# A change to a kernel

A Trainium2 kernel in Tile for eight cores. Each change is traced through the code before it is run; then its result is given, and at the end why.

## The inputs

From the reference program:

~~~python
kernel_name = 'mk_adj_resnorm_d1_adj_r2_a13a8f'
_drawn_inputs = setup_float32
def setup_float32(seed: int=0):
    np.random.seed(seed)
    _w = jnp.asarray
    def _rec_inputs():
        import jax
        import jax.numpy as jnp
        _gk = jax.random.key(0)
        x = -0.0001538 + 1 * jax.random.normal(jax.random.fold_in(_gk, 1), (128, 128, 384), jnp.float32)
        _a = jax.random.bernoulli(jax.random.fold_in(_gk, 2), 0.0625, (128, 128, 128))
        _a = jnp.logical_or(_a, jnp.swapaxes(_a, -1, -2))
        _a = jnp.logical_or(_a, jnp.eye(128, dtype=bool))
        _af = _a.astype(jnp.float32)
        _af = _af * jax.random.uniform(jax.random.fold_in(_gk, 3), (128, 128, 128), jnp.float32, 0.05, 4.42607)
        adj = _af
        return (x, adj)
    x, adj = _rec_inputs()
    def _L0_gnn_setup():
        import jax, jax.numpy as jnp
        import numpy as np
        NUM_HEADS = 12
        HIDDEN = 384
        HEAD = HIDDEN // NUM_HEADS
        SCALE = HIDDEN ** (-0.5)
        key = jax.random.key(0)
        ks = jax.random.split(key, 8)
        B, N = (16, 256)
        std = HIDDEN ** (-0.5)
        return {'x': jax.random.normal(ks[0], (B, N, HIDDEN), dtype=jnp.float32), 'encoding_bias': jax.random.normal(ks[1], (B, N, N), dtype=jnp.float32), 'Wq': jax.random.normal(ks[2], (HIDDEN, HIDDEN), dtype=jnp.float32) * std, 'Wk': jax.random.normal(ks[3], (HIDDEN, HIDDEN), dtype=jnp.float32) * std, 'Wv': jax.random.normal(ks[4], (HIDDEN, HIDDEN), dtype=jnp.float32) * std, 'bv': jax.random.normal(ks[5], (HIDDEN,), dtype=jnp.float32) * 0.01, 'Wo': jax.random.normal(ks[6], (HIDDEN, HIDDEN), dtype=jnp.float32) * std, 'bo': jax.random.normal(ks[7], (HIDDEN,), dtype=jnp.float32) * 0.01}
    _L0_gnn_all = _L0_gnn_setup()
    _L0_gnn_in = {k: v for k, v in _L0_gnn_all.items() if k in ('Wq', 'Wk', 'Wv', 'bv', 'Wo', 'bo')}
    del _L0_gnn_all
    return {'x': x, 'adj': adj, 'L0_gnn_Wq': _L0_gnn_in['Wq'], 'L0_gnn_Wk': _L0_gnn_in['Wk'], 'L0_gnn_Wv': _L0_gnn_in['Wv'], 'L0_gnn_bv': _L0_gnn_in['bv'], 'L0_gnn_Wo': _L0_gnn_in['Wo'], 'L0_gnn_bo': _L0_gnn_in['bo']}
def setup_float32(seed=0):
    import zlib
    import numpy as np
    out = dict(_drawn_inputs(seed))
    spreads = {}
    factors = {'L0_gnn_bv': 5.273, 'L0_gnn_bo': 5.82}
    for name, (base, spread) in spreads.items():
        noise = np.random.default_rng([zlib.crc32(name.encode()), seed]).standard_normal(out[name].shape)
        drawn = base * np.exp(spread * noise) if base else spread * noise
        out[name] = jnp.asarray(drawn.astype(out[name].dtype))
    for name, factor in factors.items():
        out[name] = (out[name] * factor).astype(out[name].dtype)
    return out
def setup_inputs():
    return {k: jnp.asarray(v).astype(jnp.bfloat16) for k, v in setup_float32(0).items()}
~~~

## The kernel

This version passes the check below.

~~~python
from contextlib import ExitStack
from concourse import bass, mybir
from concourse.libnrt import (
    PhysicalAddress,
    get_dma_mask_from_physical,
    logical_to_physical_core_id,
)
from concourse.masks import make_identity
BF = mybir.dt.bfloat16
F32 = mybir.dt.float32
ACT = mybir.ActivationFunctionType
ALU = mybir.AluOpType
ENG = mybir.EngineType
NB = 16
GROUPS = (1, 2, 3, 4, 4, 2)
BUFS = 3
GMAX = max(GROUPS)
NG = len(GROUPS)
START = [sum(GROUPS[:g]) for g in range(NG)]
WHERE = [(g, i) for g in range(NG) for i in range(GROUPS[g])]
H = 12
D = 32
C = 384
N = 128
SCALE = C ** (-0.5)
EPS = 1e-5
CHUNKS = [(1, 0, 128)] * 15 + [(1, 0, 64), (0, 64, 128)]
LAST = [sum(c[0] for c in CHUNKS[: k + 1]) - 1 for k in range(len(CHUNKS))]
ARMS = 256
RLO, RHI, ALIM = 1e-30, 1e15, 30.0
WARM = 6
def input_shard_spec():
    return {}
def _send_plan(arm):
    node = arm.node_id_4 if hasattr(arm, "node_id_4") else arm.pa.node_id
    first = arm.logical - arm.logical % 8
    rank = arm.logical % 8
    src = arm.pa.phys
    dst = logical_to_physical_core_id(first, node & 1, trn_type="TRN2")
    return rank, PhysicalAddress.from_phys(dst), get_dma_mask_from_physical(src % 128, dst)
PRIO = dict(
    xt=-2.87, xe=-2.81, ea=-9.12, qk=-1.46, qe=10.99, pv=0.66,
    ve=8.8, S=-8.65, exp=11.3, P=-0.04, PV=-6.39, on=-12.06,
    pt=-2.65, ot=-2.79, po=-4.15, y=-1.83, sq=15.91, rs=-20.43,
    ln=14.83, xc=-1.12, send=-12.64,
)
SPREAD = 0.89
def _prio(key):
    c = key[0]
    if c == "adc":
        return -10.0
    if c == "chk":
        return 99.0
    if c not in PRIO:
        return {"q": -12.0, "k": -11.0, "v": -3.0, "o": -1.5}.get(key[1] if len(key) > 1 else "", -1.0)
    if c in ("xt", "xe", "ea", "qk", "qe", "pv", "ve"):
        g = key[1]
        if g == 0:
            return -10 + 0.1 * PRIO[c]
        n = GROUPS[g]
        if c in ("xt", "xe", "ea"):
            i = 0.4 * key[2] / n
        elif c in ("qk", "qe"):
            i = 0.4 + 0.4 * ((3 if key[2] == "k" else 0) + key[3]) / 6
        else:
            i = 0.8 + 0.25 * key[2]
        return START[g] + SPREAD * (i - 1) * n + PRIO[c]
    return key[1] + PRIO[c]
class Sched:
    LAT = 0.2
    COLD = 5.6
    LOOK = 0.0
    SLOTS = {"m": 4, "s": 1}
    def __init__(self):
        self.ops, self.end, self.eng_of = {}, {}, {}
    def load(self, key, when):
        self.end[key] = when
        self.eng_of[key] = "-"
    def op(self, key, engs, fn, deps, alloc=(), frees=()):
        self.ops[key] = (engs, fn, deps, _prio(key), list(alloc), list(frees), len(self.ops))
    def run(self):
        readers = {}
        for key, o in self.ops.items():
            for f in o[5]:
                readers.setdefault(f, []).append(key)
        free = {"P": 0.0, "A": 0.0, "D": 0.0, "G": 0.0}
        hist = {"m": [], "s": []}
        left = dict(self.ops)
        out = []
        while left:
            cands = {}
            for key, (engs, fn, deps, prio, alloc, frees, idx) in left.items():
                if any(d not in self.end for d in deps):
                    continue
                slot, ok = 0.0, True
                need = {}
                for pool in alloc:
                    need[pool] = need.get(pool, 0) + 1
                for pool, n in need.items():
                    h = hist[pool]
                    for j in range(n):
                        pos = len(h) + j - self.SLOTS[pool]
                        if pos >= 0:
                            for r in readers[h[pos]]:
                                if r not in self.end:
                                    ok = False
                                else:
                                    slot = max(slot, self.end[r] + self.LAT)
                if not ok:
                    continue
                best = None
                for e, cst in engs.items():
                    t = max(free[e], slot)
                    for d in deps:
                        t = max(t, self.end[d] + (0.0 if self.eng_of[d] == e else self.LAT))
                    if best is None or t + cst < best[0] + best[2]:
                        best = (t, e, cst)
                cands[key] = (best, prio, idx)
            byeng = {}
            for key, (best, prio, idx) in cands.items():
                byeng.setdefault(best[1], []).append((best[0], prio, idx, key, best[2]))
            pick = None
            for e, lst in byeng.items():
                t0 = min(c[0] for c in lst)
                sel = min((c for c in lst if c[0] <= t0 + self.LOOK), key=lambda c: (c[1], c[2]))
                if pick is None or sel[0] < pick[1][0]:
                    pick = (e, sel)
            if pick is None:
                raise RuntimeError("no schedule")
            e, (t, prio, idx, key, cst) = pick
            o = left.pop(key)
            if e == "P" and t < self.COLD:
                cst *= 1.6
            free[e] = t + cst
            self.end[key] = t + cst
            self.eng_of[key] = e
            n = len(o[4])
            for j, pool in enumerate(o[4]):
                hist[pool].append(key if n == 1 else key + (j,))
            out.append((t, len(out), key, e, o[1]))
        out.sort(key=lambda r: (r[0], r[1]))
        self.makespan = max(self.end.values())
        return [(key, e, fn) for _, _, key, e, fn in out]
def kernel(tc, ins, outs):
    nc = tc.nc
    x, adj, out = ins["x"], ins["adj"], outs[0]
    pid = nc.sync.partition_id()
    with ExitStack() as outer:
        cst = outer.enter_context(tc.sbuf_pool(name="cst", bufs=1))
        st = outer.enter_context(ExitStack())
        ldx = st.enter_context(tc.sbuf_pool(name="ldx", bufs=1))
        grp = st.enter_context(tc.sbuf_pool(name="grp", bufs=BUFS))
        wk = st.enter_context(tc.sbuf_pool(name="wk", bufs=2))
        ps_s = st.enter_context(tc.psum_pool(name="ps_s", bufs=1))
        ps_m = st.enter_context(tc.psum_pool(name="ps_m", bufs=4))
        w_nat = {}
        for nm in ("q", "k", "v", "o"):
            w_nat[nm] = cst.tile([128, 3, C], BF, name="wn_" + nm)
        xs = [ldx.tile([128, GROUPS[g], C], BF, name=f"x{g}") for g in range(NG)]
        ads = [ldx.tile([128, GROUPS[g], N], BF, name=f"a{g}") for g in range(NG)]
        def load_w(eng, nm, key, split=False):
            src = ins[key][:, :].rearrange("(a p) c -> p a c", p=128)
            if split:
                for a in range(3):
                    eng.dma_start(out=w_nat[nm][:, a, :], in_=src[:, a, :])
            else:
                eng.dma_start(out=w_nat[nm][:], in_=src)
        def load_g(g):
            nc.sync.dma_start(
                out=xs[g][:], in_=x[bass.ds(pid * NB + START[g], GROUPS[g]), :, :].rearrange("b n c -> n b c")
            )
            nc.sync.dma_start(
                out=ads[g][:], in_=adj[bass.ds(pid * NB + START[g], GROUPS[g]), :, :].rearrange("b n c -> n b c")
            )
        load_w(nc.scalar, "q", "L0_gnn_Wq", True)
        load_g(0)
        load_w(nc.scalar, "k", "L0_gnn_Wk")
        load_w(nc.sync, "v", "L0_gnn_Wv")
        load_w(nc.sync, "o", "L0_gnn_Wo")
        bv = cst.tile([128, 3], BF, name="bv")
        bo = cst.tile([1, C], BF, name="bo")
        nc.sync.dma_start(out=bv[:], in_=ins["L0_gnn_bv"].rearrange("(a p) -> p a", p=128))
        nc.sync.dma_start(out=bo[:], in_=ins["L0_gnn_bo"].rearrange("(o c) -> o c", o=1))
        for g in range(1, NG):
            load_g(g)
        ident = cst.tile([128, 128], BF, name="ident")
        make_identity(nc, ident[:])
        ones1 = cst.tile([1, 128], BF, name="ones1")
        nc.vector.memset(ones1[:], 1.0)
        mhalf = cst.tile([128, 1], F32, name="mhalf")
        nc.vector.memset(mhalf[:], -0.5)
        every = cst.tile([128, 8, NB, C], BF, name="every")
        c0 = cst.tile([128, C], F32, name="c0")
        warm = nc.const_aps.tensor(0.0, [128, 128], F32)
        wT = {nm: cst.tile([128, 3, C], BF, name="wT_" + nm) for nm in "qkvo"}
        vaug = [cst.tile([128, GMAX, H, D + 1], BF, name=f"vaug{i}") for i in range(BUFS)]
        for t in vaug:
            nc.vector.memset(t[:, :, :, D], 1.0)
        rall = cst.tile([128, NB, H], F32, name="rall")
        amax = cst.tile([128, NG], F32, name="amax")
        bad = cst.tile([128, 8, 32], BF, name="bad")
        nc.vector.memset(bad[:], 0.0)
        onesc = cst.tile([128, 1], BF, name="onesc")
        nc.vector.memset(onesc[:], 1.0)
        xT, qT, kT, ea, hold = {}, {}, {}, {}, {}
        def copy(eng, dst, src):
            if eng == "A":
                nc.scalar.copy(dst, src)
            else:
                nc.vector.tensor_copy(dst, src)
        def ps(key, shape, dt):
            hold[key] = ps_m.tile(shape, dt, name="m_" + str(key[0]), tag="m")
            return hold[key]
        def cost_a(n):
            return 0.051 + n * 0.000833
        def cost_d(n):
            return 0.066 + n * 0.00104
        sch = Sched()
        def add_w(nm, *when):
            for oc in range(3):
                sch.load(("w", nm, oc), when[oc % len(when)])
                def tr(eng, oc=oc):
                    p = ps(("wt", nm, oc), [128, 3, 128], BF)
                    for kc in range(3):
                        nc.tensor.transpose(p[:, kc, :], w_nat[nm][:, oc, kc * 128 : (kc + 1) * 128], ident[:])
                def ev(eng, oc=oc):
                    copy(eng, wT[nm][:, :, oc * 128 : (oc + 1) * 128], hold[("wt", nm, oc)][:])
                sch.op(("wt", nm, oc), {"P": 0.2}, tr, [("w", nm, oc)], alloc=["m"])
                sch.op(("we", nm, oc), {"A": 0.37, "D": 0.27}, ev, [("wt", nm, oc)], frees=[("wt", nm, oc)])
        def all_w(nm):
            return [("we", nm, oc) for oc in range(3)]
        def add_c0(when):
            sch.load(("w", "b"), when)
            def mm(eng):
                pc = ps(("c0",), [128, C], F32)
                for c in range(3):
                    nc.tensor.matmul(
                        pc[:],
                        lhsT=bv[:, c : c + 1].to_broadcast([128, 128]),
                        rhs=wT["o"][:, c, :],
                        start=c == 0,
                        stop=False,
                    )
                nc.tensor.matmul(pc[:], lhsT=ones1[:], rhs=bo[:], start=False, stop=True)
            def ev(eng):
                copy(eng, c0[:], hold[("c0",)][:])
            sch.op(("c0",), {"P": 0.8}, mm, all_w("o") + [("w", "b")], alloc=["m"])
            sch.op(("c0e",), {"A": 0.37, "D": 0.47}, ev, [("c0",)], frees=[("c0",)])
        def add_group(g, when):
            n = GROUPS[g]
            sch.load(("x", g), when)
            sch.load(("ad", g), when + 0.2)
            done_g = [("S", b) for b in range(START[g - BUFS], START[g - BUFS + 1])] if g >= BUFS else []
            done_v = [("PV", b) for b in range(START[g - BUFS], START[g - BUFS + 1])] if g >= BUFS else []
            done_x = (
                [("pv", g - BUFS, i) for i in range(GROUPS[g - BUFS])]
                + [("qk", g - BUFS, nm, oc) for nm in "qk" for oc in range(3)]
                if g >= BUFS
                else []
            )
            done_e = [("P", b) for b in range(START[g - BUFS], START[g - BUFS + 1])] if g >= BUFS else []
            def adc(eng):
                nc.vector.tensor_reduce(
                    amax[:, g : g + 1],
                    ads[g][:].rearrange("p b n -> p (b n)"),
                    mybir.AxisListType.X,
                    ALU.max,
                    apply_absolute_value=True,
                )
            sch.op(("adc", g), {"D": 0.08 + 0.135 * n}, adc, [("ad", g)])
            xe = []
            for b0 in range(0, n, 2):
                nb = min(2, n - b0)
                def tr(eng, b0=b0, nb=nb):
                    if g not in xT:
                        xT[g] = grp.tile([128, 3, GMAX * N], BF, name="xT")
                        ea[g] = grp.tile([128, GMAX, N], BF, name="ea")
                    p = ps(("xt", g, b0), [128, 2, 4, 128], BF)
                    for i in range(nb):
                        for kc in range(3):
                            nc.tensor.transpose(
                                p[:, i, kc, :], xs[g][:, b0 + i, kc * 128 : (kc + 1) * 128], ident[:]
                            )
                        nc.tensor.transpose(p[:, i, 3, :], ads[g][:, b0 + i, :], ident[:])
                sch.op(("xt", g, b0), {"P": 0.265 * nb}, tr, [("x", g), ("ad", g)] + done_x + done_e, alloc=["m"])
                for i in range(nb):
                    def ev(eng, b0=b0, i=i):
                        b = b0 + i
                        copy(eng, xT[g][:, :, b * N : (b + 1) * N], hold[("xt", g, b0)][:, i, 0:3, :])
                    sch.op(("xe", g, b0 + i), {"A": 0.37, "D": 0.27}, ev, [("xt", g, b0)], frees=[("xt", g, b0)])
                    xe.append(("xe", g, b0 + i))
                def eaf(eng, b0=b0, nb=nb):
                    nc.scalar.activation(ea[g][:, b0 : b0 + nb, :], hold[("xt", g, b0)][:, 0:nb, 3, :], ACT.Exp)
                sch.op(("ea", g, b0), {"A": 0.16 + 0.05 * nb}, eaf, [("xt", g, b0)], frees=[("xt", g, b0)])
            for nm in "qk":
                tab = qT if nm == "q" else kT
                for oc in range(3):
                    def mm(eng, nm=nm, oc=oc, tab=tab):
                        if g not in tab:
                            tab[g] = grp.tile([128, 3, GMAX * N], BF, name=nm + "T")
                        p = ps(("qk", g, nm, oc), [128, GMAX * N], F32)
                        for kc in range(3):
                            nc.tensor.matmul(
                                p[:, 0 : n * N],
                                lhsT=wT[nm][:, kc, oc * 128 : (oc + 1) * 128],
                                rhs=xT[g][:, kc, 0 : n * N],
                                start=kc == 0,
                                stop=kc == 2,
                            )
                    def ev(eng, nm=nm, oc=oc, tab=tab):
                        copy(eng, tab[g][:, oc, 0 : n * N], hold[("qk", g, nm, oc)][:, 0 : n * N])
                    key = ("qk", g, nm, oc)
                    sch.op(key, {"P": 0.198 * n}, mm, xe + [("we", nm, oc)] + done_g, alloc=["m"])
                    sch.op(
                        ("qe", g, nm, oc),
                        {"A": cost_a(n * N), "D": cost_d(n * N)},
                        ev,
                        [key],
                        frees=[key],
                    )
            for i in range(n):
                def mm(eng, i=i):
                    p = ps(("pv", g, i), [128, C], F32)
                    for kc in range(3):
                        nc.tensor.matmul(
                            p[:],
                            lhsT=xT[g][:, kc, i * N : (i + 1) * N],
                            rhs=wT["v"][:, kc, :],
                            start=kc == 0,
                            stop=kc == 2,
                        )
                def ev(eng, i=i):
                    copy(eng, vaug[g % BUFS][:, i, :, 0:D], hold[("pv", g, i)][:].rearrange("p (h d) -> p h d", d=D))
                key = ("pv", g, i)
                sch.op(key, {"P": 0.59}, mm, [("xe", g, i)] + all_w("v") + done_v, alloc=["m"])
                sch.op(("ve", g, i), {"A": 0.371, "D": 0.465}, ev, [key], frees=[key])
        sl, el, P, xc, onl, otl, yl, sml, rsl = {}, {}, {}, {}, {}, {}, {}, {}, {}
        def add_batch(b):
            g, i = WHERE[b]
            def f_s(eng):
                s = ps_s.tile([128, 4, 512], F32, name="s")
                for c in range(3):
                    for r in range(4):
                        nc.tensor.matmul(
                            s[:, r, c * 128 : (c + 1) * 128],
                            lhsT=kT[g][32 * r : 32 * r + 32, c, i * N : (i + 1) * N],
                            rhs=qT[g][32 * r : 32 * r + 32, c, i * N : (i + 1) * N],
                            start=True,
                            stop=True,
                            tile_position=(32 * r, 0),
                        )
                sl[b] = s
            def f_exp(eng):
                el[b] = wk.tile([128, 4, 3, N], BF, name="e")
                nc.scalar.activation(
                    el[b][:], sl[b][:, :, 0:384].rearrange("p r (c n) -> p r c n", c=3), ACT.Exp, scale=SCALE
                )
            def f_p(eng):
                P[b] = wk.tile([128, 4, 3, N], BF, name="p")
                nc.vector.tensor_tensor(
                    P[b][:].rearrange("p r c n -> p (r c) n"),
                    el[b][:].rearrange("p r c n -> p (r c) n"),
                    ea[g][:, i : i + 1, :].to_broadcast([128, 12, N]),
                    ALU.mult,
                )
            def f_pv(eng):
                o = ps(("o", b), [128, H, D + 1], F32)
                for h in range(H):
                    c, r = divmod(h, 4)
                    nc.tensor.matmul(
                        o[:, h, :], lhsT=P[b][:, r, c, :], rhs=vaug[g % BUFS][:, i, h, :], start=True, stop=True
                    )
            def f_on(eng):
                o = hold[("o", b)]
                nc.vector.reciprocal(rall[:, b, :], o[:, :, D])
                on = wk.tile([128, H, D], BF, name="on")
                nc.vector.tensor_tensor(
                    on[:], o[:, :, 0:D], rall[:, b, :].unsqueeze(2).to_broadcast([128, H, D]), ALU.mult
                )
                onl[b] = on
            def f_pt(eng):
                pt = ps(("pt", b), [128, C], BF)
                onf = onl[b][:].rearrange("p h d -> p (h d)")
                for c in range(3):
                    nc.tensor.transpose(pt[:, c * 128 : (c + 1) * 128], onf[:, c * 128 : (c + 1) * 128], ident[:])
            def f_ot(eng):
                otl[b] = wk.tile([128, 3, N], BF, name="oT")
                copy(eng, otl[b][:], hold[("pt", b)][:].rearrange("p (c n) -> p c n", c=3))
            def f_po(eng):
                po = ps(("po", b), [128, C], F32)
                for c in range(3):
                    nc.tensor.matmul(po[:], lhsT=otl[b][:, c, :], rhs=wT["o"][:, c, :], start=c == 0, stop=c == 2)
            def f_xc(eng):
                xc[b] = wk.tile([128, C], F32, name="xc", bufs=3)
                (nc.gpsimd if eng == "G" else nc.vector).tensor_tensor(xc[b][:], xs[g][:, i, :], c0[:], ALU.add)
            def f_y(eng):
                y = wk.tile([128, C], F32, name="y", bufs=3)
                sm = wk.tile([128, 4], F32, name="sm", bufs=3)
                nc.vector.scalar_tensor_tensor(
                    y[:], hold[("po", b)][:], 1.0, xc[b][:], ALU.mult, ALU.add, accum_out=sm[:, 0:1]
                )
                nc.vector.tensor_scalar(sm[:, 1:2], sm[:, 0:1], -1.0 / C, None, ALU.mult)
                yl[b], sml[b] = y, sm
            def f_sq(eng):
                junk = wk.tile([128, C], BF, name="junk")
                y, sm = yl[b], sml[b]
                if eng == "A":
                    nc.scalar.activation(junk[:], y[:], ACT.Square, bias=sm[:, 1:2], accum_out=sm[:, 2:3])
                else:
                    nc.vector.scalar_tensor_tensor(
                        junk[:], y[:], sm[:, 1:2], y[:], ALU.add, ALU.mult, accum_out=sm[:, 2:3]
                    )
            def f_rs(eng):
                sm = sml[b]
                nc.gpsimd.tensor_scalar(sm[:, 3:4], sm[:, 2:3], 1.0 / C, EPS, ALU.mult, ALU.add)
                rsl[b] = wk.tile([128, 1], F32, name="rs", bufs=3)
                nc.gpsimd.tensor_tensor(rsl[b][:], sm[:, 3:4], mhalf[:], ALU.pow)
            def f_ln(eng):
                e = nc.gpsimd if eng == "G" else nc.vector
                e.tensor_scalar(every[:, 0, b, :], yl[b][:], sml[b][:, 1:2], rsl[b][:], ALU.add, ALU.mult)
            def old(name, n=2):
                return [(name, b - n)] if b >= n else []
            nmd = [("qe", g, nm, oc) for nm in "qk" for oc in range(3)]
            sch.op(("S", b), {"P": 0.37}, f_s, nmd, alloc=["s"])
            sch.op(("exp", b), {"A": 1.33}, f_exp, [("S", b)] + old("P"), frees=[("S", b)])
            sch.op(("P", b), {"D": 0.87}, f_p, [("exp", b), ("ea", g, i - i % 2)] + old("PV"))
            sch.op(("PV", b), {"P": 0.43}, f_pv, [("P", b), ("ve", g, i)], alloc=["m"])
            sch.op(("on", b), {"D": 0.75}, f_on, [("PV", b)] + old("pt"), frees=[("PV", b)])
            sch.op(("pt", b), {"P": 0.2}, f_pt, [("on", b)], alloc=["m"])
            sch.op(("ot", b), {"A": 0.37, "D": 0.27}, f_ot, [("pt", b)] + old("po"), frees=[("pt", b)])
            sch.op(("po", b), {"P": 0.59}, f_po, [("ot", b)] + all_w("o"), alloc=["m"])
            sch.op(("xc", b), {"G": 0.87, "D": 0.48}, f_xc, [("c0e",)] + old("y", 3))
            sch.op(("y", b), {"D": 0.67}, f_y, [("po", b), ("xc", b)] + old("ln", 3), frees=[("po", b)])
            sch.op(("sq", b), {"A": 0.6, "D": 0.6}, f_sq, [("y", b)])
            sch.op(("rs", b), {"G": 0.8}, f_rs, [("sq", b)])
            sch.op(("ln", b), {"G": 0.7, "D": 0.42}, f_ln, [("rs", b)])
            ks = [k for k in range(len(CHUNKS)) if LAST[k] == b]
            if ks:
                sch.op(("send", b), {"G": 0.55 * len(ks)}, lambda eng: [exchange(k) for k in ks], [("ln", q) for q in range(b + 1)])
        def add_check():
            def f(eng):
                rr = rall[:].rearrange("p b h -> p (b h)")
                u = wk.tile([128, NB * H], F32, name="cu")
                cnt = wk.tile([128, 4], F32, name="cnt")
                nc.vector.tensor_scalar(u[:], rr, RLO, RHI, ALU.max, ALU.min)
                nc.vector.scalar_tensor_tensor(u[:], u[:], 1.0, rr, ALU.mult, ALU.is_equal)
                nc.vector.scalar_tensor_tensor(
                    u[:], rr, 1.0 / N, u[:], ALU.not_equal, ALU.mult, accum_out=cnt[:, 0:1]
                )
                nc.vector.tensor_reduce(cnt[:, 1:2], amax[:], mybir.AxisListType.X, ALU.max)
                nc.vector.tensor_scalar(cnt[:, 2:3], cnt[:, 0:1], float(NB * H), None, ALU.is_lt)
                nc.vector.scalar_tensor_tensor(bad[:, 0, 0:1], cnt[:, 1:2], ALIM, cnt[:, 2:3], ALU.is_gt, ALU.max)
            sch.op(("chk",), {"D": 1.5}, f, [("on", b) for b in range(NB)] + [("adc", g) for g in range(NG)])
        cc = st.enter_context(
            tc.collective(
                replica_groups=[list(range(8))],
                shared_outs=[every[:, 1:8, :, :], bad[:, 1:8, :]],
                sems=len(CHUNKS) + 1,
            )
        )
        outv = out[:, :, :].rearrange("(r b) n c -> n r b c", r=8)
        tiny = cst.tile([128, 1], F32, name="tiny")
        nc.vector.memset(tiny[:], 0.0)
        def masks0(arm):
            node = arm.pa.node_id & 1
            first = arm.logical - arm.logical % 8
            dst = arm.pa.phys % 128
            res = []
            for r in range(1, 8):
                src = logical_to_physical_core_id(first + r, node, trn_type="TRN2")
                res.append(bin(get_dma_mask_from_physical(src, dst)).count("1"))
            return res
        def exchange(k):
            nb, p0, p1 = CHUNKS[k]
            b1 = sum(c[0] for c in CHUNKS[: k + 1])
            b0 = b1 - max(nb, 1)
            sem = cc.sems[k]
            for arm in tc.SwitchCoreId([ENG.Pool, ENG.SP], n=ARMS):
                rank, pa, mask = _send_plan(arm)
                if rank == 0:
                    if k == 0:
                        cc.wait_entry_barrier(synchronizes=[tiny[:]])
                    cc.wait_inc(sem, sum(masks0(arm)), acquire=[every[p0:p1, 1:8, b0:b1, :]])
                    for b in range(b0, b1):
                        nc.sync.dma_start(out=outv[p0:p1, :, b, :], in_=every[p0:p1, :, b, :])
                else:
                    cc.remote_dma(
                        every[p0:p1, rank, b0:b1, :],
                        every[p0:p1, 0, b0:b1, :],
                        remote_sem=sem,
                        pid=pa.pnc,
                        routing_id=pa.rid,
                        dma_engine_mask=mask,
                    )
        def exchange_bad():
            sem = cc.sems[len(CHUNKS)]
            for arm in tc.SwitchCoreId([ENG.Pool], n=ARMS):
                rank, pa, mask = _send_plan(arm)
                if rank == 0:
                    cc.wait_inc(sem, sum(masks0(arm)), acquire=[bad[:, 1:8, :]])
                else:
                    cc.remote_dma(
                        bad[:, rank, 0:2],
                        bad[:, 0, 0:2],
                        remote_sem=sem,
                        pid=pa.pnc,
                        routing_id=pa.rid,
                        dma_engine_mask=mask,
                    )
        st.enter_context(tc.manual_schedule(engines={ENG.PE, ENG.Activation, ENG.DVE}))
        pw = ps_m.tile([128, 512], F32, name="pwarm", tag="m")
        for _ in range(WARM):
            nc.tensor.matmul(pw[:, 0:128], lhsT=warm, rhs=warm, start=True, stop=True)
        add_group(0, 4.1)
        add_w("q", 2.4, 2.7, 3.0)
        add_w("k", 3.85)
        add_w("v", 5.2)
        add_w("o", 6.1)
        add_c0(6.3)
        for g in range(1, NG):
            add_group(g, 6.1 + sum(GROUPS[1 : g + 1]) * 0.46)
        for b in range(NB):
            add_batch(b)
        add_check()
        for key, eng, fn in sch.run():
            fn(eng)
        exchange_bad()
        pb = ps_m.tile([1, 8], F32, name="pbad", tag="m")
        nc.tensor.matmul(pb[:], lhsT=onesc[:], rhs=bad[:, :, 0], start=True, stop=True)
        flag = cst.tile([1, 1], mybir.dt.int32, name="flag")
        with nc.allow_low_precision("counts of rows, exact"):
            nc.vector.tensor_reduce(flag[:], pb[:], mybir.AxisListType.X, ALU.add)
        st.close()
        count = nc.values_load(flag[0:1, 0:1], min_val=0, max_val=1024)
        with tc.If(count > 0):
            _exact(tc, ins, out, wT, ident, ones1, mhalf, bo)
def _exact(tc, ins, out, wT, ident, ones1, mhalf, bo):
    nc = tc.nc
    x, adj = ins["x"], ins["adj"]
    AX = mybir.AxisListType.X
    with ExitStack() as st:
        cp = st.enter_context(tc.sbuf_pool(name="xcst", bufs=1))
        sb = st.enter_context(tc.sbuf_pool(name="xsb", bufs=1))
        ps_s = st.enter_context(tc.psum_pool(name="xps_s", bufs=1))
        ps_m = st.enter_context(tc.psum_pool(name="xps_m", bufs=4))
        bvr = cp.tile([1, C], BF, name="bvr")
        nc.sync.dma_start(out=bvr[:], in_=ins["L0_gnn_bv"].rearrange("(o c) -> o c", o=1))
        rows = {}
        for nm, row in (("v", bvr), ("o", bo)):
            p = ps_m.tile([128, C], F32, name="xpb", tag="m")
            nc.tensor.matmul(p[:], lhsT=ones1[:], rhs=row[:], start=True, stop=True)
            rows[nm] = cp.tile([128, C], F32, name="xrow_" + nm)
            nc.vector.tensor_copy(rows[nm][:], p[:])
        with tc.For_i(0, 128, 1) as ib:
            xb = sb.tile([128, C], BF, name="xb")
            ab = sb.tile([128, N], BF, name="ab")
            nc.sync.dma_start(out=xb[:], in_=x[bass.ds(ib, 1), :, :].rearrange("o n c -> n (o c)"))
            nc.sync.dma_start(out=ab[:], in_=adj[bass.ds(ib, 1), :, :].rearrange("o n c -> n (o c)"))
            def transposed(src, name):
                p = ps_m.tile([128, C], BF, name="xpt", tag="m")
                for c in range(3):
                    nc.tensor.transpose(p[:, c * 128 : (c + 1) * 128], src[:, c * 128 : (c + 1) * 128], ident[:])
                t = sb.tile([128, 3, N], BF, name=name)
                nc.vector.tensor_copy(t[:], p[:].rearrange("p (c n) -> p c n", c=3))
                return t
            def project(lhs, nm):
                p = ps_m.tile([128, C], F32, name="xpp", tag="m")
                for kc in range(3):
                    nc.tensor.matmul(p[:], lhsT=lhs[:, kc, :], rhs=wT[nm][:, kc, :], start=kc == 0, stop=kc == 2)
                return p
            xt = transposed(xb, "xt")
            qk = {}
            for nm in "qk":
                p = ps_m.tile([128, 3, N], F32, name="xpq", tag="m")
                for oc in range(3):
                    for kc in range(3):
                        nc.tensor.matmul(
                            p[:, oc, :],
                            lhsT=wT[nm][:, kc, oc * 128 : (oc + 1) * 128],
                            rhs=xt[:, kc, :],
                            start=kc == 0,
                            stop=kc == 2,
                        )
                qk[nm] = sb.tile([128, 3, N], BF, name="x" + nm)
                nc.scalar.copy(qk[nm][:], p[:])
            v = sb.tile([128, C], BF, name="xv")
            nc.vector.tensor_tensor(v[:], project(xt, "v")[:], rows["v"][:], ALU.add)
            s = ps_s.tile([128, 4, 512], F32, name="xs")
            for c in range(3):
                for r in range(4):
                    nc.tensor.matmul(
                        s[:, r, c * 128 : (c + 1) * 128],
                        lhsT=qk["q"][32 * r : 32 * r + 32, c, :],
                        rhs=qk["k"][32 * r : 32 * r + 32, c, :],
                        start=True,
                        stop=True,
                        tile_position=(32 * r, 0),
                    )
            a = sb.tile([128, 12, N], F32, name="xa")
            for r in range(4):
                nc.vector.scalar_tensor_tensor(
                    a[:, 3 * r : 3 * r + 3, :],
                    s[:, r, 0:384].rearrange("p (c n) -> p c n", c=3),
                    SCALE,
                    ab[:].unsqueeze(1).to_broadcast([128, 3, N]),
                    ALU.mult,
                    ALU.add,
                )
            st4 = sb.tile([128, 4, H], F32, name="xst")
            mx, mn, z, t = (st4[:, j, :] for j in range(4))
            nc.vector.tensor_reduce(mx, a[:], AX, ALU.max)
            nc.vector.tensor_reduce(mn, a[:], AX, ALU.min)
            nc.vector.tensor_tensor(a[:], a[:], mx.unsqueeze(2).to_broadcast([128, 12, N]), ALU.subtract)
            nc.scalar.activation(a[:], a[:], ACT.Exp)
            nc.vector.tensor_reduce(z, a[:], AX, ALU.add)
            nc.vector.reciprocal(z, z)
            nc.vector.tensor_scalar(t, mx, 0.0, None, ALU.is_equal)
            nc.vector.scalar_tensor_tensor(t, mn, 0.0, t, ALU.is_equal, ALU.mult)
            nc.vector.tensor_scalar(t, t, -1.0, 1.0, ALU.mult, ALU.add)
            nc.vector.tensor_tensor(z, z, t, ALU.mult)
            pn = sb.tile([128, 12, N], BF, name="xpn")
            nc.vector.tensor_tensor(pn[:], a[:], z.unsqueeze(2).to_broadcast([128, 12, N]), ALU.mult)
            pT = sb.tile([128, 12, N], BF, name="xpT")
            for q in range(3):
                p = ps_m.tile([128, 4, N], BF, name="xpx", tag="m")
                for j in range(4):
                    nc.tensor.transpose(p[:, j, :], pn[:, 4 * q + j, :], ident[:])
                nc.vector.tensor_copy(pT[:, 4 * q : 4 * q + 4, :], p[:])
            o = ps_m.tile([128, H, D], F32, name="xo", tag="m")
            for h in range(H):
                c, r = divmod(h, 4)
                nc.tensor.matmul(
                    o[:, h, :], lhsT=pT[:, 3 * r + c, :], rhs=v[:, h * D : (h + 1) * D], start=True, stop=True
                )
            on = sb.tile([128, C], BF, name="xon")
            nc.vector.tensor_copy(on[:], o[:].rearrange("p h d -> p (h d)"))
            y = sb.tile([128, C], F32, name="xy")
            nc.vector.tensor_tensor(y[:], project(transposed(on, "xot"), "o")[:], rows["o"][:], ALU.add)
            sm = sb.tile([128, 4], F32, name="xsm")
            nc.vector.scalar_tensor_tensor(y[:], y[:], 1.0, xb[:], ALU.mult, ALU.add, accum_out=sm[:, 0:1])
            nc.vector.tensor_scalar(sm[:, 1:2], sm[:, 0:1], -1.0 / C, None, ALU.mult)
            ob = sb.tile([128, C], BF, name="xob")
            nc.scalar.activation(ob[:], y[:], ACT.Square, bias=sm[:, 1:2], accum_out=sm[:, 2:3])
            nc.vector.tensor_scalar(sm[:, 2:3], sm[:, 2:3], 1.0 / C, EPS, ALU.mult, ALU.add)
            nc.gpsimd.tensor_tensor(sm[:, 3:4], sm[:, 2:3], mhalf[:], ALU.pow)
            nc.vector.tensor_scalar(ob[:], y[:], sm[:, 1:2], sm[:, 3:4], ALU.add, ALU.mult)
            nc.sync.dma_start(out=out[bass.ds(ib, 1), :, :].rearrange("o n c -> n (o c)"), in_=ob[:])
~~~

## The check

Each version is built for the chip and then run in the instruction-level simulator with its race detector on. The run must end, and the outputs must be finite and agree with the reference within bounds. A version can fail by a data race, a semaphore race, a deadlock, NaN or inf, wrong values, a read of memory that it has not written, or a refusal by the build. The simulator fills memory that was never written with NaN and refuses most reads of bytes that still belong to an earlier tile. Tile gives a tile its slot at its first write; tiles of one tag take their slots in the order in which the code first writes them, while other ready work may be reordered; a deadlock over slots is found when the kernel is built.

## Change 1, to the kernel above

~~~diff
--- before.py
+++ after.py
@@ -12,7 +12,7 @@
 ALU = mybir.AluOpType
 ENG = mybir.EngineType
 NB = 16
-GROUPS = (1, 2, 3, 4, 4, 2)
+GROUPS = (1, 2, 4, 4, 3, 2)
 BUFS = 3
 GMAX = max(GROUPS)
 NG = len(GROUPS)
@@ -39,16 +39,19 @@
     dst = logical_to_physical_core_id(first, node & 1, trn_type="TRN2")
     return rank, PhysicalAddress.from_phys(dst), get_dma_mask_from_physical(src % 128, dst)
 PRIO = dict(
-    xt=-2.87, xe=-2.81, ea=-9.12, qk=-1.46, qe=10.99, pv=0.66,
-    ve=8.8, S=-8.65, exp=11.3, P=-0.04, PV=-6.39, on=-12.06,
-    pt=-2.65, ot=-2.79, po=-4.15, y=-1.83, sq=15.91, rs=-20.43,
-    ln=14.83, xc=-1.12, send=-12.64,
+    xt=-3.24, xe=5.5, ea=-2.1, qk=-1.47, qe=21.97, pv=0.73,
+    ve=11.5, S=-16.04, exp=26.82, P=8.09, PV=-13.89, on=-19.2,
+    pt=1.0, ot=-3.51, po=-7.68, y=-3.89, sq=28.14, rs=-33.39,
+    ln=21.52, xc=0.78, send=-32.18,
 )
-SPREAD = 0.89
+SPREAD = 0.86
+FINE = {}
 def _prio(key):
+    return _base(key) + FINE.get("/".join(map(str, key)), 0.0)
+def _base(key):
     c = key[0]
-    if c == "adc":
-        return -10.0
+    if c in ("adc", "adf"):
+        return START[key[1]] if c == "adc" else 10.0
     if c == "chk":
         return 99.0
     if c not in PRIO:
@@ -68,8 +71,8 @@
     return key[1] + PRIO[c]
 class Sched:
     LAT = 0.2
-    COLD = 5.6
-    LOOK = 0.0
+    COLD, HOT = 5.05, 11.9
+    LOOK = 0.025
     SLOTS = {"m": 4, "s": 1}
     def __init__(self):
         self.ops, self.end, self.eng_of = {}, {}, {}
@@ -83,7 +86,7 @@
         for key, o in self.ops.items():
             for f in o[5]:
                 readers.setdefault(f, []).append(key)
-        free = {"P": 0.0, "A": 0.0, "D": 0.0, "G": 0.0}
+        free = {"P": 2.95, "A": 0.0, "D": 0.0, "G": 0.0}
         hist = {"m": [], "s": []}
         left = dict(self.ops)
         out = []
@@ -131,6 +134,8 @@
             o = left.pop(key)
             if e == "P" and t < self.COLD:
                 cst *= 1.6
+            elif e == "P" and t < self.HOT:
+                cst *= 0.83
             free[e] = t + cst
             self.end[key] = t + cst
             self.eng_of[key] = e
@@ -197,7 +202,8 @@
         for t in vaug:
             nc.vector.memset(t[:, :, :, D], 1.0)
         rall = cst.tile([128, NB, H], F32, name="rall")
-        amax = cst.tile([128, NG], F32, name="amax")
+        amax = cst.tile([128, GMAX * N], BF, name="amax")
+        nc.vector.memset(amax[:], 0.0)
         bad = cst.tile([128, 8, 32], BF, name="bad")
         nc.vector.memset(bad[:], 0.0)
         onesc = cst.tile([128, 1], BF, name="onesc")
@@ -260,14 +266,10 @@
             )
             done_e = [("P", b) for b in range(START[g - BUFS], START[g - BUFS + 1])] if g >= BUFS else []
             def adc(eng):
-                nc.vector.tensor_reduce(
-                    amax[:, g : g + 1],
-                    ads[g][:].rearrange("p b n -> p (b n)"),
-                    mybir.AxisListType.X,
-                    ALU.max,
-                    apply_absolute_value=True,
-                )
-            sch.op(("adc", g), {"D": 0.08 + 0.135 * n}, adc, [("ad", g)])
+                nc.gpsimd.tensor_tensor(
+                    amax[:, 0 : n * N], amax[:, 0 : n * N], ads[g][:].rearrange("p b n -> p (b n)"), ALU.abs_max
+                )
+            sch.op(("adc", g), {"G": 0.12 + 0.29 * n}, adc, [("ad", g)])
             xe = []
             for b0 in range(0, n, 2):
                 nb = min(2, n - b0)
@@ -447,10 +449,16 @@
                 nc.vector.scalar_tensor_tensor(
                     u[:], rr, 1.0 / N, u[:], ALU.not_equal, ALU.mult, accum_out=cnt[:, 0:1]
                 )
-                nc.vector.tensor_reduce(cnt[:, 1:2], amax[:], mybir.AxisListType.X, ALU.max)
+                nc.vector.tensor_reduce(cnt[:, 1:2], amax[:, 0:N], mybir.AxisListType.X, ALU.max)
                 nc.vector.tensor_scalar(cnt[:, 2:3], cnt[:, 0:1], float(NB * H), None, ALU.is_lt)
                 nc.vector.scalar_tensor_tensor(bad[:, 0, 0:1], cnt[:, 1:2], ALIM, cnt[:, 2:3], ALU.is_gt, ALU.max)
-            sch.op(("chk",), {"D": 1.5}, f, [("on", b) for b in range(NB)] + [("adc", g) for g in range(NG)])
+            def fold(eng):
+                w = GMAX * N
+                while w > N:
+                    w //= 2
+                    nc.gpsimd.tensor_tensor(amax[:, 0:w], amax[:, 0:w], amax[:, w : 2 * w], ALU.abs_max)
+            sch.op(("adf",), {"G": 1.2}, fold, [("adc", g) for g in range(NG)])
+            sch.op(("chk",), {"D": 1.5}, f, [("sq", NB - 1), ("adf",)])
         cc = st.enter_context(
             tc.collective(
                 replica_groups=[list(range(8))],
~~~

### Trace

**Step 1. The hunks in order.**
- `GROUPS` becomes `(1, 2, 4, 4, 3, 2)`; START, WHERE and the shapes of `x{g}` and `a{g}` follow.
- - `PRIO`, `SPREAD`, `FINE` and `_base` alter emission order; `adf` joins the keys.
- `COLD, HOT`, `LOOK = 0.025`, `free["P"] = 2.95` and the 0.83 factor alter modelled times.
- `amax` goes from `[128, NG]` F32 to `[128, 512]` BF, with a DVE memset.
- `adc` moves from a DVE reduce to a Pool `tensor_tensor` with `ALU.abs_max`.
- `chk` reads `amax[:, 0:N]`; a Pool `fold` is added; the deps of `chk` become `("sq", 15)` and `("adf",)`.

**Step 2. Group indices.** The sum is 1+2+4+4+3+2 = 16, so NB still fits. START is 0, 1, 3, 7, 11, 14. GMAX stays 4, so a `qk` PSUM tile is 512 F32 = 2048 B, one bank. For g=0, one pair loop has nb=1. For g=3, b0 is 0 and 2, both nb=2. For g=4 (n=3), b0=0 has nb=2 and b0=2 has nb=1; `xe` covers 0, 1, 2, and P's dependency `("ea", g, i - i % 2)` names b0=0 or 2, both of which exist. For g=5, batches 14 and 15 use b0=0. Every key named has an op.

**Step 3. Reuse of the three group buffers.** For g=3, `done_g` is S of batches 0..0; for g=4, batches 1..2; for g=5, batches 3..6. Those are exactly groups 0, 1 and 2. `xt` waits on `done_x + done_e`, `qk` on `done_g`, `pv` on `done_v`. So the last readers of xT, ea, qT, kT and `vaug[g % BUFS]` are emitted before the new writer, and Tile adds the waits from access history. Slot order therefore matches code order.

**Step 4. Can the looser pick break emission order?** With LOOK = 0.025 an engine may take an op starting slightly later than the earliest candidate. Its start is still `max(free[e], slot)` and at least each dependency's end. Every cost is positive, including after ×0.83. Sorting by start therefore puts an op after its deps and after the readers that free its PSUM slot. Allocating ops are all on P, whose `free` rises strictly, so `hist` order equals emitted order. The topology holds.

**Step 5. Can "no schedule" be raised, or the four m slots jam?** Readers of `wt`, `xt`, `qk`, `pv`, `c0` and `pt` need little: `we`, `xe`, `ea`, `qe` and `ve` depend on their producer alone, and `ot` adds `po(b-2)`. A risky one is `on(b)`, which needs `pt(b-2)`, itself an m allocation. PV has priority b-13.89 against b+1 for pt, so PV is preferred. But S has one slot freed by a 1.33 exp, and S (0.37) with two latencies of 0.2 comes before the next exp, so on average a PV becomes ready at most about every 2.1, while `on` (0.75, lowest priority number among DVE work) and pt (0.2) fit between. Four PVs held with pt two behind unissued is not reached at that pace. The full simulated run was not done by hand, so a little doubt remains.

**Step 6. New names in priorities.** `("adf",)` has no index 1. `START[key[1]] if c == "adc" else 10.0` tests c first, so `key[1]` is not evaluated for it. `"/".join(map(str, key))` works for any key, and `FINE` is empty. `("c0",)` still falls to `key[1] if len(key) > 1 else ""`. No exception.

**Step 7. Who writes amax before adc reads it?** `nc.vector.memset(amax[:], 0.0)` covers all 512 columns. With g=0, `adc` touches 0:128 (n·N = 128); with g=2 it touches 0:512; with g=5, 0:256. Columns beyond are zeros or earlier maxima. `ads[g]` rearranged is `[128, n*128]`, matching. The Trainium skill's GPSIMD page warns that consecutive Pool instructions are no barrier between cores, only where one reads partitions another core wrote; here every partition stays with its core, and Tile puts waits on the read-after-write anyway.

**Step 8. Fold by hand.** w=512: becomes 256, combining 0:256 with 256:512. w=256: becomes 128, combining 0:128 with 128:256. w=128 is not above N, so it stops. `chk` reads 0:128, which holds the maximum of all columns. In-place output equals in0 exactly; in1 is disjoint. `adf` depends on all six `adc`, so it is emitted after them. It closes.

**Step 9. Operand legality and values.** Pool reads and writes SBUF only; all operands are bf16 of equal shape. Maxima of bf16 magnitudes are exact in bf16. Adjacency stays near 4.43 and non-negative, so the `ALIM` = 30 test yields 0 as before. `cnt[:, 1:2]` is F32, and max into it is no low-precision sum. Whether Pool accepts `abs_max` is not settled by the printed lines; the Trainium skill does not say.

**Step 10. Are all 16 `rall` rows written before chk?** Previously every `on` was a dep; now only `sq(15)`. Backward: sq15, y15, po15, ot15, pt15, on15; and on15 needs pt13, hence on13, on11 down to on1. y15 needs ln12, and so on12, on10 and the other evens below. on14 is left outside. Could it be emitted after chk, so that chk reads `rall[:, 14, :]` before it is written? S14 and S15 share group 5's deps and S14 has the smaller priority; S15 must wait for exp14, as SLOTS["s"] is 1. P14 is thus ready over a microsecond before P15, and whenever both wait, P14 wins. PV14 likewise precedes PV15. on14 needs pt12, on15 needs pt13, and the same argument puts pt12 first. on14's priority is 14-19.2, below other late DVE work. After on15 there remain pt, ot, po, y and sq, over 2 µs. on14 lands well before chk.

**Step 11. Space.** Per partition: every 98304; weights and transposes 18432; vaug 9504; c0 1536; amax 1024; other constants about 3000; ldx 16384; grp 30720; wk about 27800. That sums to about 206,700 B against about 212,992, over 6 KB spare. The growth is 1000 B.

**Step 12. Pool neighbours.** `adc` and `fold` sit among xc, rs, ln and the sends on Pool. Rank 0's `cc.wait_inc` blocks Pool until the other cores send; their sends need nothing of rank 0's adc. `exchange_bad` still follows chk through `bad`. Semaphores and increments are untouched.

**Step 13. Weighing.** No failure was traced. The riskiest new access is chk's read of `rall` row 14, closed by the single S slot and `key[1] + PRIO[c]` ordering. The remaining doubt is `abs_max` on Pool and the slot schedule. The forecast is a pass.

Verdict before the run: it passes the check (chance of passing: 83 in 100).

### Result

The version was refused by the build.

~~~text
AssertionError: tensor_tensor on nc.gpsimd: abs_max with in0 dt.bfloat16, in1 dt.bfloat16 and out dt.bfloat16 has no Pool-engine datapath: with a floating-point out the Pool engine runs only pow, or add, subtract and mult on floating-point inputs (neuron-cc: NCC_IBIR766 "the Pool engine only supports pow/add/subtract/mult for float TensorTensor", or NCC_IXCG966 / NCC_IXCG083 when in0 is a 32- or 64-bit integer); use nc.vector.tensor_tensor
~~~

## Trying a fix

Step 9 left Pool's acceptance of `abs_max` open, and the message answers it: `in0`, `in1` and `out` are all `dt.bfloat16`, as `amax` and `ads[g]` are, and with a floating-point out Pool runs only `pow`, add, subtract and mult. The call in `fold` has the same operator and dtypes, so both need `nc.vector`.

~~~diff
--- before.py
+++ after.py
@@ -267,8 +267,8 @@
             done_e = [("P", b) for b in range(START[g - BUFS], START[g - BUFS + 1])] if g >= BUFS else []
             def adc(eng):
-                nc.gpsimd.tensor_tensor(
+                nc.vector.tensor_tensor(
                     amax[:, 0 : n * N], amax[:, 0 : n * N], ads[g][:].rearrange("p b n -> p (b n)"), ALU.abs_max
                 )
-            sch.op(("adc", g), {"G": 0.12 + 0.29 * n}, adc, [("ad", g)])
+            sch.op(("adc", g), {"D": 0.08 + 0.135 * n}, adc, [("ad", g)])
             xe = []
             for b0 in range(0, n, 2):
@@ -457,6 +457,6 @@
                 while w > N:
                     w //= 2
-                    nc.gpsimd.tensor_tensor(amax[:, 0:w], amax[:, 0:w], amax[:, w : 2 * w], ALU.abs_max)
-            sch.op(("adf",), {"G": 1.2}, fold, [("adc", g) for g in range(NG)])
+                    nc.vector.tensor_tensor(amax[:, 0:w], amax[:, 0:w], amax[:, w : 2 * w], ALU.abs_max)
+            sch.op(("adf",), {"D": 0.6}, fold, [("adc", g) for g in range(NG)])
             sch.op(("chk",), {"D": 1.5}, f, [("sq", NB - 1), ("adf",)])
         cc = st.enter_context(
~~~

No `abs_max` is left on Pool, and the message itself names `nc.vector.tensor_tensor` as the place for it. The running maximum, the fold and all tile sizes stay, so space is unchanged. The new risk is the emission order: `adc` and `adf` now take modelled DVE time, which could shift `on(14)` or the four m slots. The dependency keys still force `adc`, `adf`, `chk` in turn, so this risk looks small. Chance of passing: 86 in 100.

The patched version stopped with an error in the simulator.

~~~text
concourse.bass_interp.WorkerFailure: Worker process crashed during simulation: 1 (exit code 1), 2 (exit code 1), 3 (exit code 1), 4 (exit code 1), 5 (exit code 1), 6 (exit code 1), 7 (exit code 1), 8 (exit code 1)
Worker 1 raised NotImplementedError: DVE TensorTensor wait:S[DVE_88]>=6 out=[dt.bfloat16@amax_174_set:[[512, 128], [1, 128]]] in=[dt.bfloat16@amax_174_set:[[512, 128], [1, 128]], dt.bfloat16@a0_124_set:[[128, 128], [1, 128]]] op=AluOpType.abs_max  update:S[DVE_88]++1 layer=timed_kernel: abs_max has no VectorE implementation on trn2 (neuron-cc rejects it); use GpSimd
(The other workers' errors are in this exception's `raised`, and on stderr.)
~~~

### A second try, on top of the first

The run shows the first fault gone: the build accepts the kernel. The patch fell short, since the same operator fails on the other engine. The stopped instruction is `adc` for group 0: out and first input are `amax` at `[[512, 128], [1, 128]]`, the second is `a0` at `[[128, 128], [1, 128]]`, and `abs_max` as a two-tensor operation has no VectorE implementation on trn2. Its hint "use GpSimd" leads back to the build's refusal, because these operands are bf16. `fold` carries the same slip. So neither engine can keep the running elementwise maximum this way. The repair can supply the maximum magnitude per partition in a form both stages take. The passing kernel had one: `tensor_reduce` with `apply_absolute_value=True` into one F32 column of `amax` per group. It writes all NG columns, so the memset and the fold fall away, and `chk` must depend on every `adc`.

~~~diff
--- before.py
+++ after.py
@@ -203,6 +203,5 @@
             nc.vector.memset(t[:, :, :, D], 1.0)
         rall = cst.tile([128, NB, H], F32, name="rall")
-        amax = cst.tile([128, GMAX * N], BF, name="amax")
-        nc.vector.memset(amax[:], 0.0)
+        amax = cst.tile([128, NG], F32, name="amax")
         bad = cst.tile([128, 8, 32], BF, name="bad")
         nc.vector.memset(bad[:], 0.0)
@@ -267,6 +266,10 @@
             done_e = [("P", b) for b in range(START[g - BUFS], START[g - BUFS + 1])] if g >= BUFS else []
             def adc(eng):
-                nc.vector.tensor_tensor(
-                    amax[:, 0 : n * N], amax[:, 0 : n * N], ads[g][:].rearrange("p b n -> p (b n)"), ALU.abs_max
+                nc.vector.tensor_reduce(
+                    amax[:, g : g + 1],
+                    ads[g][:].rearrange("p b n -> p (b n)"),
+                    mybir.AxisListType.X,
+                    ALU.max,
+                    apply_absolute_value=True,
                 )
             sch.op(("adc", g), {"D": 0.08 + 0.135 * n}, adc, [("ad", g)])
@@ -450,14 +453,8 @@
                     u[:], rr, 1.0 / N, u[:], ALU.not_equal, ALU.mult, accum_out=cnt[:, 0:1]
                 )
-                nc.vector.tensor_reduce(cnt[:, 1:2], amax[:, 0:N], mybir.AxisListType.X, ALU.max)
+                nc.vector.tensor_reduce(cnt[:, 1:2], amax[:], mybir.AxisListType.X, ALU.max)
                 nc.vector.tensor_scalar(cnt[:, 2:3], cnt[:, 0:1], float(NB * H), None, ALU.is_lt)
                 nc.vector.scalar_tensor_tensor(bad[:, 0, 0:1], cnt[:, 1:2], ALIM, cnt[:, 2:3], ALU.is_gt, ALU.max)
-            def fold(eng):
-                w = GMAX * N
-                while w > N:
-                    w //= 2
-                    nc.vector.tensor_tensor(amax[:, 0:w], amax[:, 0:w], amax[:, w : 2 * w], ALU.abs_max)
-            sch.op(("adf",), {"D": 0.6}, fold, [("adc", g) for g in range(NG)])
-            sch.op(("chk",), {"D": 1.5}, f, [("sq", NB - 1), ("adf",)])
+            sch.op(("chk",), {"D": 1.5}, f, [("sq", NB - 1)] + [("adc", g) for g in range(NG)])
         cc = st.enter_context(
             tc.collective(
~~~

Every remaining `abs_max` is gone, and each replaced operation is one that the passing kernel already ran. All six `adc` precede `chk`, so each column of `amax` is written before it is read, and the tile shrinks from 1024 B to 24 B. The new groups, priorities and scheduler stay. What remains is a fault hidden so far: the new emission order on DVE, with `on(14)` before `chk` and the four m slots. That keeps some doubt. Chance of passing: 88 in 100.

The patched version passed the check.

The pass confirms that `tensor_reduce` with `apply_absolute_value=True` cures the fault for the check, with the new groups and scheduler kept; nothing was run on a chip. It gives up the Pool `adc`, the running maximum and `fold`; the name `adf` stays unused in `_base`. The first try's "both need `nc.vector`" was false: the second run refused that `tensor_tensor` too. That `on(14)` precedes `chk` still rests on the schedule.

## Why change 1 failed

Two rules decide the case, and both come from the messages. A float `tensor_tensor` on Pool runs only pow, add, subtract and mult. On VectorE, trn2 has no two-tensor form of `abs_max` at all. Moving the call to the other engine therefore could not help.

Before the change, the absolute value was an option of a DVE `tensor_reduce`, whose operation was plain `ALU.max`; that form protected these lines.

On a chip. The build refuses this version, so no program exists and nothing reaches a chip.

The trace in hindsight. Step 9 went wrong. It looked at the right operation, left open whether Pool accepts `abs_max`, and step 13 then passed it as a small residual doubt. Legality of the new operation on its new engine was the riskiest change, and it received less weight than `rall` row 14. The printed code did offer a warning: every Pool `tensor_tensor` in the passing kernel uses `ALU.add` or `ALU.pow`, and every max runs on `nc.vector`. It also never used `abs_max` as a two-tensor operation on any engine, which was a warning against the first try as well.

Step 8 called the fold closed on ranges and dependencies alone, though it carries the same illegal operation.

Step 12 was also false on one point, though it did not decide the result: `cc.wait_inc` as called here does not block Pool. It only declares the coming count and executes nothing; rank 0's later reads and writes of the buffers in `acquire=` wait for it.

To carry over. When a change turns a reduction into an elementwise operation or moves it to another engine, check the ALU operation together with the instruction form and the dtypes on that engine. For a float `tensor_tensor`, Pool runs only pow, add, subtract and mult, and VectorE on trn2 has no `abs_max`. A reduction that takes the absolute value as an option does not show that `abs_max` exists as an operation.
